# A change to a kernel

A Trainium2 kernel in raw Bass. Each change is traced through the code before it is run; then its result is given, and at the end why.

## The inputs

The reference program's inputs, by name, type and shape:

~~~text
L0_attn_hidden_states: float32 [16, 512, 128]
L0_attn_w_attn: float32 [384, 128]
L0_attn_b_attn: float32 [384]
L0_attn_w_proj: float32 [128, 128]
L0_attn_b_proj: float32 [128]
L0_ffn_Wg: float32 [128, 8]
L0_ffn_bg: float32 [8]
L0_ffn_W1: float32 [8, 128, 512]
L0_ffn_b1: float32 [8, 512]
L0_ffn_W2: float32 [8, 512, 128]
L0_ffn_b2: float32 [8, 128]
L1_attn_w_Q: float32 [128, 128]
L1_attn_w_K: float32 [128, 128]
L1_attn_w_V: float32 [128, 128]
L1_ffn_w_gate: float32 [352, 128]
L1_ffn_w_up: float32 [352, 128]
L1_ffn_w_down: float32 [128, 352]
~~~

## The kernel

This version passes the check below. Parts that the changes do not touch are left out, as marked.

~~~python
from contextlib import ExitStack
import concourse.bass as bass
from concourse import mybir
P = 128
F32 = mybir.dt.float32
BF16 = mybir.dt.bfloat16
U32 = mybir.dt.uint32
I32 = mybir.dt.int32
ALU = mybir.AluOpType
ACT = mybir.ActivationFunctionType
X_AXIS = mybir.AxisListType.X
S = 512
TT = S // P
E = 128
H = 16
D = E // H
G = 4
HG = H // G
VW = 32
PARTS = 3
MAXROW = 96
HALF = P // 2
SLAB = PARTS * D
MAX_ROWS = (MAXROW, 32)
# ... lines 25 to 31 left out
QUADS = G * TT
# ... lines 33 to 37 left out
    def sb(self, name, shape, dt=F32):
        return self.ctx.enter_context(self.nc.sbuf_tensor(name, shape, dt))
    def sem(self, name):
        return self.ctx.enter_context(self.nc.semaphore(name))
def stack_parts(sp, stacks, scratch, g, stacked):
    for which, stack in enumerate(stacks):
# ... lines 44 to 46 left out
            def copy(row, part, step, blocks):
                sp.dma_start(stack[row:row + blocks * D, slots:slots + 2, :].rearrange("p h t -> p (h t)"),
                             bass.AP(scratch.tensor, base + part * P * S, [[step * P * S, blocks], [H * S, D], [1, 2 * S]])
                             ).then_inc(stacked, 16)
# ... lines 51 to 65 left out
NE = 8
FC = 4
HID = 352
CHUNKS = [(c, min(P, HID - c)) for c in range(0, HID, P)]
BLOCK = 16
# ... lines 71 to 74 left out
class Quantiser:
    def __init__(self, nc, tmp, step, rows, nblocks):
        self.nc, self.step, self.rows, self.nblocks = nc, step, rows, nblocks
        self.amax, self.scale, self.over_scale, self.inv = (tmp["scales"][0:rows, k, 0:nblocks] for k in range(4))
        self.q, self.c = (tmp[name][0:rows, 0:nblocks * BLOCK] for name in ("quotient", "rounder"))
        self.tmp = tmp
    def blocks(self, a):
        return a.rearrange("p (b k) -> p b k", k=BLOCK)
    def over(self, per_block):
        return per_block.unsqueeze(2).broadcast_to([self.rows, self.nblocks, BLOCK])
    def largest(self, src, part=0, parts=1):
        n = self.nblocks // parts
        return self.nc.vector.tensor_reduce(self.amax[:, part * n:(part + 1) * n], src.rearrange("p (b k) -> p b k", k=BLOCK),
                                            X_AXIS, ALU.max, apply_absolute_value=True)
    def divisor(self, dve, base):
        dve.wait_ge(self.step, (base + 1))
        self.nc.vector.tensor_scalar(self.over_scale, self.amax, SIXTH_AND_MORE, 1e-12, ALU.mult, ALU.max
                                     ).then_inc(self.step, 1)
    def inverse(self, dve, base):
        dve.wait_ge(self.step, (base + 2))
        self.nc.vector.reciprocal(self.inv, self.over_scale).then_inc(self.step, 1)
    def quotient(self, dve, base, src):
        dve.wait_ge(self.step, (base + 3))
        self.nc.vector.tensor_tensor(self.blocks(self.q), self.blocks(src), self.over(self.inv), ALU.mult).then_inc(self.step, 1)
    def sizes(self, act, base, sized):
        act.wait_ge(self.step, (base + 4))
        self.nc.scalar.activation(self.c, self.q, ACT.Abs, scale=UP).then_inc(sized, 1)
    def sizes_by_bits(self, dve, base, sized, n):
        dve.wait_ge(self.step, (base + 4))
        self.nc.vector.tensor_scalar(self.c.bitcast(I32), self.q.bitcast(I32), 0x7FFFFFFF, None, ALU.bitwise_and).then_inc(sized, 1)
        dve.wait_ge(sized, 2 * n + 1)
        self.nc.vector.tensor_scalar(self.c, self.c, UP, None, ALU.mult).then_inc(sized, 1)
    def raised(self, dve, sized, n):
        dve.wait_ge(sized, n)
        self.nc.vector.scalar_tensor_tensor(self.q, self.c, LEAST, self.q, ALU.max, ALU.add).then_inc(self.step, 1)
    def lowered(self, dve, base, rounded):
        dve.wait_ge(self.step, (base + 5))
        self.nc.vector.scalar_tensor_tensor(self.q, self.c, LEAST, self.q, ALU.max, ALU.subtract).then_inc(rounded, 1)
    def scales(self, eng, base, scaled):
        eng.wait_ge(self.step, (base + 1))
        eng.tensor_scalar(self.scale, self.amax, -1.0 / 6.0, -1e-12, ALU.mult, ALU.min).then_inc(scaled, 1)
    def dequantised(self, eng, dst):
        return eng.tensor_tensor(self.blocks(dst), self.blocks(self.q), self.over(self.scale), ALU.mult)
# ... lines 118 to 125 left out
ST = STEP * TT
TILE = 256
LANES = 4
# ... lines 129 to 133 left out
class Uses:
    def __init__(self, NB, middle, end, ring_of, first, last, ahead, only, pairs):
        self.NB, self.ahead, self.only = NB, ahead, only
        self.at = {}
# ... lines 138 to 141 left out
        for s in range(first, last):
            for j in range(HG):
                if j == HG // 2:
                    if self.max_quad(s) is not None and pairs:
                        for pair in range(2):
                            use("s", ("max", self.max_quad(s), pair))
# ... lines 148 to 154 left out
                use(ring_of[key[0]], key)
    def max_quad(self, s):
        return s if 0 <= s < QUADS * self.NB else None
    def exp_quad(self, s):
# ... lines 159 to 167 stand in the diff
def routed_rows(NB):
    return NB * S + TILE
def expert_tiles(NB):
    most = 2 * NB * S // TILE + NE - 1
# ... lines 172 to 174 left out
def layer_zero(nc, m, psum, dram, NB):
    wqk, wv, x = m["wqk0"], m["wv0"], m["x"]
    ident, ident_bf = m["ident"], m["ident_bf"]
    s_banks, t_banks, pv_bank = psum[0:S_BANKS], psum[S_BANKS:S_BANKS + T_BANKS], psum[7]
    scratch = dram["scratch"]
    LN = 7
    F = 12
# ... lines 182 to 187 left out
    MIDDLE = [("rowmax", g, 4 * g + 6) for g in range(G)] + [("out", g, F + 4 * g + 6) for g in range(G)] + [
        ("xnT", 0, -18), ("attnT", 0, F + 20), ("x2T", 0, F + 29)]
    END = [("v", 0, -3), ("qk", 0, -14), ("qk", 1, -13), ("proj", 0, F + 21), ("gate", 0, F + 31), ("rank", 0, F + 36),
           ("count", 0, F + 39)]
    ACT_WORK = [("normalise2", 0, F + 26), ("normalise2", 1, F + 27), ("ratio", 0, F + 34)]
    DVE_WORK = [("clear_keys", 0, -25), ("key_rows", 0, -22), ("first_normalise", 0, -21), ("second_keys", 0, -20),
# ... lines 194 to 196 left out
    POOL_WORK = [("split_max", g, 4 * g + 4) for g in range(G)]
# ... lines 198 to 201 left out
    SP_WORK = [("max_out", g, 4 * g + 7) for g in range(G)] + [("parts", 0, -11), ("parts", 1, -9)]
# ... lines 203 to 212 left out
    FIRST, LAST = -30, QUADS * (NB - 1) + F + 40
    uses = Uses(NB, MIDDLE, END, RING, FIRST, LAST, F, ONLY, False)
    at, due = uses.at, uses.due
# ... lines 216 to 218 left out
    with ExitStack() as ctx:
        mem = Mem(nc, ctx)
        sb = lambda name, shape, dt=F32: mem.sb("l0_" + name, shape, dt)
        sem = lambda name: mem.sem("l0_" + name)
        q_stack, k_stack, v_aug = m["q_stack"], m["k_stack"], m["v_aug"]
        probs = sb("probs", [P, PSLOTS, S])
        stats, mean_var, rstd = sb("stats", [P, TT, 6]), sb("mean_var", [P, TT, 2]), sb("rstd", [P, 4, TT])
        xn, xnT = sb("xn", [P, TT, E]), sb("xnT", [P, S])
# ... lines 227 to 232 left out
        oT, recip, attn = sb("oT", [P, S]), sb("recip", [P, TT * HG]), sb("attn", [P, 2, TT, E])
# ... lines 234 to 239 left out
        gap, ratio, total, share = sb("gap", [P, ST]), sb("ratio", [P, ST]), sb("total", [P, ST]), sb("share", [P, ST, 2])
        selected, placed = sb("selected", [P, ST, 2, NE]), sb("placed", [P, ST, 2, NE])
        either, place = sb("either", [P, ST, NE], BF16), sb("place", [P, ST, NE])
        in_step, before = sb("in_step", [P, NE]), sb("before", [P, NE], BF16)
# ... lines 244 to 250 left out
        count, tiles, ends = sb("count", [P, NE]), sb("tiles", [P, NE]), sb("ends", [P, NE])
# ... lines 252 to 254 left out
        s_mm, s_read, t_mm, t_read = sem("s_mm"), sem("s_read"), sem("t_mm"), sem("t_read")
# ... lines 256 to 265 left out
        const, step, ratio_ready, slot_ready = sem("const"), sem("step"), sem("ratio_ready"), sem("slot_ready")
        scattered = [sem(f"scattered{i}") for i in range(4)]
        table, filled = sem("table"), sem("filled")
# ... lines 269 to 398 left out
                nc.gpsimd.tensor_tensor(r, var, m["minus_half"][:, 0:TT], ALU.pow).then_inc(step_, 1)
# ... lines 400 to 523 left out
            def t_bank(key):
                p = at[key]
                if p >= T_BANKS:
                    pe.wait_ge(t_read, p - T_BANKS + 1)
                return t_banks[p % T_BANKS]
# ... lines 529 to 1001 left out
def experts(nc, m, psum, dram, NB):
    ident = m["ident"]
# ... lines 1004 to 1010 left out
    with ExitStack() as ctx:
        mem = Mem(nc, ctx)
        sb = lambda name, shape, dt=F32: mem.sb("experts_" + name, shape, dt)
        sem = lambda name: mem.sem("experts_" + name)
# ... lines 1015 to 1021 left out
        fp4_tmp = {"scales": sb("fp4_scales", [P, 4, HID // BLOCK]), "quotient": sb("fp4_quotient", [P, HID]),
                   "rounder": sb("fp4_rounder", [P, HID])}
        loaded = [sem(f"loaded{k}") for k in range(LANES)]
        stored = [sem(f"stored{k}") for k in range(LANES)]
# ... lines 1026 to 1116 left out
        def _(dve):
# ... lines 1118 to 1140 left out
            def upper_constants(i):
                stack = (*m["k_stack"], *m["q_stack"])[i]
# ... lines 1143 to 1147 left out
            for j in range(-2, NJ):
# ... lines 1149 to 1153 left out
                if j >= 0:
                    e = dve.value_load(m["tile_expert"][0:1, j:j + 1], min_val=0, max_val=NE - 1)
                    dve.wait_ge(y_mm, j + 1)
                    if turn_of(j) is not None:
                        _, _, cols, rows_, dst = turns[turn_of(j)]
                        nc.vector.tensor_copy(dst, y_bank[j % 2][0:cols, TILE:TILE + rows_])
                    if j >= LANES:
                        dve.wait_ge(stored[j % LANES], 16 * (j // LANES))
                    nc.vector.tensor_tensor(y[j % LANES][:, :, :], y_bank[j % 2][:, 0:TILE].rearrange("p (s e) -> p s e", s=SUB),
                                            m["b2"][:, e, :].unsqueeze(1).broadcast_to([P, SUB, E]), ALU.add).then_inc(y_ready, 1)
# ... lines 1164 to 1167 left out
def layer_one(nc, m, psum, dram, NB, out):
    wqk, wv, x = m["wqk1"], m["wv1"], m["x"]
    ident, ident_bf = m["ident"], m["ident_bf"]
    s_pairs, t_banks, pv_bank = m["bank_pairs"], psum[4:4 + T_BANKS_1], psum[7]
    scratch = dram["scratch"]
    NC = len(CHUNKS)
# ... lines 1174 to 1196 stand in the diff
    with ExitStack() as ctx:
        mem = Mem(nc, ctx)
        sb = lambda name, shape, dt=F32: mem.sb("l1_" + name, shape, dt)
        sem = lambda name: mem.sem("l1_" + name)
        q_stack, k_stack, v_aug = m["q_stack"], m["k_stack"], m["v_aug"]
        probs = sb("probs", [P, PSLOTS, S])
        stats, mean_var, rstd = sb("stats", [P, TT, 6]), sb("mean_var", [P, TT, 2]), sb("rstd", [P, 4, TT])
        xn, xnT = sb("xn", [P, TT, E]), sb("xnT", [P, S])
# ... lines 1205 to 1210 left out
        oT, recip, attn = sb("oT", [P, S]), sb("recip", [P, TT * HG]), sb("attn", [P, 2, TT, E])
        slot_now, chosen_rows = sb("slot_now", [P, TT * 2], I32), sb("chosen_rows", [P, TT * 2, E])
        stats4, mean_var4, rstd4 = sb("stats4", [P, TT, 6]), sb("mean_var4", [P, TT, 2]), sb("rstd4", [P, 4, TT])
        xn4, xq, xqT = sb("xn4", [P, TT * E]), sb("xq", [P, TT * E]), sb("xqT", [P, S])
        h, hq, hqT = sb("h", [P, TT * HID]), sb("hq", [P, TT * HID]), sb("hqT", [P, NC, S])
        result = sb("result", [P, 2, S])
        x_scales, h_scales = sb("x_scales", [P, 4, S // BLOCK]), sb("h_scales", [P, 4, TT * HID // BLOCK])
        s_mm, s_read, t_mm, t_read = sem("s_mm"), sem("s_read"), sem("t_mm"), sem("t_read")
        stats_done, ln_step, xn_ready = sem("stats_done"), sem("ln_step"), sem("xn_ready")
        split_step, parts_out = sem("split_step"), sem("parts_out")
        stacked = [sem(f"stacked{g}") for g in range(G)]
        rowmax_step, max_rows = sem("rowmax_step"), sem("max_rows")
        pv_done, oT_ready, recip_done, x_done = sem("pv_done"), sem("oT_ready"), sem("recip_done"), sem("x_done")
        slot_copied, gathered, combined = sem("slot_copied"), sem("gathered"), sem("combined")
        stats4_done, ln4_step, xn4_ready = sem("stats4_done"), sem("ln4_step"), sem("xn4_ready")
        x_step, x_scaled, x_sized, x_rounded, x_quant = sem("x_step"), sem("x_scaled"), sem("x_sized"), sem("x_rounded"), sem("x_quant")
        h_step, h_scaled, h_sized, h_rounded, h_quant = sem("h_step"), sem("h_scaled"), sem("h_sized"), sem("h_rounded"), sem("h_quant")
# ... lines 1228 to 1233 stand in the diff
            return at[(kind, QUADS * b + TT * g + TT - 1, HG - 1 if kind == "exp" else 1)] + 1
        @block.sync
        def _(sp):
            def stack(b, g):
                sp.wait_ge(parts_out, 32 * (b + 1))
                if b >= 2:
                    sp.wait_ge(t_mm, group_end("exp", b - 2, g))
                stack_parts(sp, (q_stack[b % 2], k_stack[b % 2]), scratch, g, stacked[g])
            def parts(b, which):
# ... lines 1243 to 1245 left out
                dst = bass.AP(scratch.tensor, which * PARTS * P * S, [[S, P], [P * S, PARTS], [1, S]])
                sp.dma_start(dst, qk_parts[which][:, :, :]).then_inc(parts_out, 16)
            def max_out(b, g):
                sp.wait_ge(t_read, at[("rowmax", b, g)] + 1)
                stack_max(sp, q_stack[b % 2], rowmaxT, g, max_rows)
            def store(b):
# ... lines 1252 to 1257 stand in the diff
                        max_out(b, k)
                    if kind == "parts":
                        parts(b, k)
                    if kind == "stack":
# ... lines 1262 to 1269 stand in the diff
                if k == 0:
                    if b >= 1:
                        pool.wait_ge(gathered, 16 * 2 * TT * b)
                        pool.wait_ge(combined, 3 * b)
# ... lines 1274 to 1278 left out
            def combine(b, part):
                pair = chosen_rows[:, :, :].rearrange("p (t k) e -> p t k e", k=2)
# ... lines 1281 to 1284 left out
                else:
                    pool.wait_ge(combined, 3 * b + 1)
                    nc.gpsimd.tensor_tensor(pair[:, :, 0, :], pair[:, :, 0, :], pair[:, :, 1, :], ALU.add).then_inc(combined, 1)
                    pool.wait_ge(combined, 3 * b + 2)
                    xb = x[:, b, :].rearrange("p (t e) -> p t e", t=TT)
                    nc.gpsimd.tensor_tensor(xb, xb, pair[:, :, 0, :], ALU.add).then_inc(combined, 1)
# ... lines 1291 to 1299 left out
                nc.gpsimd.tensor_tensor(r, var, m["minus_half"][:, 0:TT], ALU.pow).then_inc(ln_step, 1)
# ... lines 1301 to 1317 left out
            def split(b, which):
# ... lines 1319 to 1330 left out
            def split_max(b, g):
                n = b * G + g
                src, parts, rest = rowmax[:, g % 2, :], rowmax_parts, rowmax_rest
# ... lines 1334 to 1345 left out
            def add_x(b):
# ... lines 1347 to 1349 left out
            def factors4(b):
# ... lines 1351 to 1357 left out
                nc.gpsimd.tensor_tensor(r, var, m["minus_half"][:, 0:TT], ALU.pow).then_inc(ln4_step, 1)
# ... lines 1359 to 1377 left out
            def add_down(b):
                pool.wait_ge(t_read, at[("down", b, 1)] + 1)
                nc.gpsimd.tensor_tensor(result[:, b % 2, :], result[:, b % 2, :], x[:, b, :], ALU.add).then_inc(added, 1)
            for s in slots:
                for kind, b, k in due(POOL_WORK, s):
# ... lines 1383 to 1398 left out
                    if kind == "xscales":
                        if b >= 1:
                            pool.wait_ge(x_quant, b)
                        xw.scales(pool, QUANT_STEPS * b, x_scaled)
                    if kind == "xq":
                        scaled_x(b)
                    if kind == "hscales":
                        if b >= 1:
                            pool.wait_ge(h_quant, b)
                        hw.scales(pool, QUANT_STEPS * b, h_scaled)
                    if kind == "hq":
# ... lines 1410 to 1415 stand in the diff
            def s_pair(key):
                p = at[key]
                if p >= S_PAIRS:
                    pe.wait_ge(s_read, p - S_PAIRS + 1)
                return s_pairs[p % S_PAIRS]
            def t_bank(key):
                p = at[key]
                if p >= T_BANKS_1:
                    pe.wait_ge(t_read, p - T_BANKS_1 + 1)
                return t_banks[p % T_BANKS_1]
            def scores_for_max(a, pair):
# ... lines 1427 to 1491 left out
            def gate(b, t):
# ... lines 1493 to 1495 left out
                nc.tensor.matmul(bank[:, 0:HID], xqT[:, t * P:(t + 1) * P], m["w_in_T"][:, 0, :],
                                 start=True, stop=True).then_inc(t_mm, 1)
            def up(b, k):
                pair = s_pair(("up", b, k))
                for i in range(2):
                    t = 2 * k + i
                    last = nc.tensor.matmul(pair[:, i * S:i * S + HID], xqT[:, t * P:(t + 1) * P], m["w_in_T"][:, 1, :],
                                            start=True, stop=True)
                last.then_inc(s_mm, 1)
            def turned_hq(b, k):
                c, r = CHUNKS[k]
                if k == 0:
                    pe.wait_ge(h_quant, b + 1)
                bank = t_bank(("turn", b, k))
                for t in range(TT):
                    last = nc.tensor.transpose(bank[0:r, t * P:(t + 1) * P], hq[:, t * HID + c:t * HID + c + r], ident[:, :])
                last.then_inc(t_mm, 1)
            def down(b, half):
                if half == 0:
                    pe.wait_ge(t_read, at[("turn", b, NC - 1)] + 1)
                bank = t_bank(("down", b, half))
                for i in range(TT // 2):
                    t = half * TT // 2 + i
                    for k, (c, r) in enumerate(CHUNKS):
# ... lines 1520 to 1525 stand in the diff
                    if j == HG // 2:
                        if a is not None:
                            for pair in range(2):
                                scores_for_max(a, pair)
                        for kind, b, k in due(MIDDLE, s):
                            if kind == "xnT":
                                turned_rows(b)
                            if kind == "rowmax":
                                turned_max(b, k)
                            if kind == "xqT":
# ... lines 1536 to 1541 stand in the diff
                    probs_v(uses.exp_quad(s - 1))
                for kind, b, k in due(END, s):
                    if kind == "out":
                        turned_out(b, k)
                    if kind == "qk":
                        project(b, k)
                    if kind == "v":
                        values(b)
                    if kind == "gate":
                        gate(b, k)
                    if kind == "up":
# ... lines 1553 to 1558 stand in the diff
                act.wait_ge(t_mm, at[key] + 1)
                return t_banks[at[key] % T_BANKS_1]
            def exp(a, j):
                bank = written(("exp", a, j))
                if a >= 2:
                    act.wait_ge(pv_done, a - 1)
                nc.scalar.activation(probs[:, (a * HG + j) % PSLOTS, :], bank[:, :], ACT.Exp, scale=SCALE).then_inc(t_read, 1)
            def read(kind, b, k):
                bank = written((kind, b, k))
                if kind == "xnT":
                    if b >= 1:
                        act.wait_ge(t_mm, at[("v", b - 1, 0)] + 1)
                        act.wait_ge(t_mm, at[("qk", b - 1, 1)] + 1)
                    nc.scalar.copy(xnT[:, :], bank[:, :]).then_inc(t_read, 1)
                if kind == "qk":
                    if b >= 1:
                        act.wait_ge(split_step, 8 * b - 4 + 4 * k)
                    nc.scalar.activation(qk_f[k][:, :], bank[:, :], ACT.Identity, bias=0.0).then_inc(t_read, 1)
                if kind == "v":
                    if b >= 2:
                        act.wait_ge(pv_done, QUADS * (b - 1))
                    nc.scalar.copy(v_aug[b % 2][:, :, :, 0:D], bank[:, :].rearrange("p (t h d) -> p t h d", t=TT, h=H)
                                   ).then_inc(t_read, 1)
                if kind == "rowmax":
                    if b > 0 or k > 0:
                        act.wait_ge(max_rows, 16 * MAX_DMAS * (b * G + k))
                    nc.scalar.copy(rowmaxT[:, :], bank[:, :].bitcast(BF16)[0:PARTS * HG * TT, 0:P]).then_inc(t_read, 1)
                if kind == "xqT":
                    if b >= 1:
                        act.wait_ge(s_mm, at[("up", b - 1, 1)] + 1)
                    nc.scalar.copy(xqT[:, :], bank[:, :]).then_inc(t_read, 1)
                if kind == "gate":
                    if b >= 1:
                        act.wait_ge(h_rounded, b)
                    nc.scalar.activation(h[:, k * HID:(k + 1) * HID], bank[:, 0:HID], ACT.Silu).then_inc(t_read, 1)
                if kind == "turn":
                    c, r = CHUNKS[k]
                    if b >= 1:
                        act.wait_ge(t_mm, at[("down", b - 1, 1)] + 1)
                    nc.scalar.copy(hqT[0:r, k, :], bank[0:r, :]).then_inc(t_read, 1)
                if kind == "down":
# ... lines 1600 to 1605 stand in the diff
                if n >= 1:
                    act.wait_ge(s_mm, at[("out", *divmod(n - 1, G))] + 1)
                nc.scalar.copy(oT[:, :], pv_bank[:, :]).then_inc(oT_ready, 1)
            def normalise4(b):
                act.wait_ge(ln4_step, LN * (b + 1))
                if b >= 1:
                    act.wait_ge(x_rounded, b)
                for t in range(TT):
# ... lines 1614 to 1619 stand in the diff
                        for kind, b, k in due(MIDDLE, s):
                            if RING[kind] == "t":
                                read(kind, b, k)
                    if j == 1 and uses.exp_quad(s - 2) is not None and uses.exp_quad(s - 2) % TT == TT - 1:
                        take_out(*divmod(uses.exp_quad(s - 2) // TT, G))
                    if uses.exp_quad(s) is not None:
                        exp(uses.exp_quad(s), j)
                for kind, b, k in due(END, s):
                    if RING[kind] == "t":
                        read(kind, b, k)
                for kind, b, k in due(ACT_WORK, s):
                    if kind == "normalise4":
                        normalise4(b)
                    if kind == "xsizes":
# ... lines 1634 to 1639 stand in the diff
                dve.wait_ge(s_mm, at[key] + 1)
                return s_pairs[at[key] % S_PAIRS]
            def take_max(a, pair):
                b, quad = divmod(a, QUADS)
                g, t = divmod(quad, TT)
                banks = written(("max", a, pair))
                if t == 0 and pair == 0 and b * G + g >= 2:
                    dve.wait_ge(rowmax_step, 4 * (b * G + g - 1))
                largest = rowmax[:, g % 2, :].rearrange("p (k i t) -> p i k t", k=2, t=TT)[:, pair, :, TT - 1 - t]
                nc.vector.tensor_reduce(largest, banks[:, :].rearrange("p (k n) -> p k n", k=2), X_AXIS, ALU.max).then_inc(s_read, 1)
            def read(kind, b, k):
                bank = written((kind, b, k))
                if kind == "out":
# ... lines 1653 to 1655 left out
                    if n >= 1:
                        dve.wait_ge(s_read, at[("out", *divmod(n - 1, G))] + 1)
                    nc.vector.reciprocal(r, o[:, :, :, D]).then_inc(recip_done, 1)
                    dve.wait_ge(recip_done, n + 1)
                    if k == 0 and b >= 2:
                        dve.wait_ge(x_done, b - 1)
                    dst = attn[:, b % 2, :, k * HG * D:(k + 1) * HG * D].rearrange("p t (j d) -> p t j d", j=HG)
                    nc.vector.tensor_tensor(dst, o[:, :, :, 0:D], r.unsqueeze(3).broadcast_to([P, TT, HG, D]),
                                            ALU.mult).then_inc(s_read, 1)
                if kind == "up":
                    tiles = h[:, 2 * k * HID:2 * (k + 1) * HID]
                    each = tiles.rearrange("p (t n) -> p t n", t=2)
                    dve.wait_ge(t_read, at[("gate", b, 2 * k + 1)] + 1)
                    nc.vector.tensor_tensor(each, each, bank[:, :].rearrange("p (t n) -> p t n", t=2)[:, :, 0:HID],
                                            ALU.mult).then_inc(s_read, 1)
                    dve.wait_ge(s_read, at[("up", b, k)] + 1)
                    if k == 0 and b >= 1:
                        dve.wait_ge(h_scaled, b)
# ... lines 1674 to 1679 stand in the diff
                    dve.wait_ge(done, 2 * b)
                dve.wait_ge(*ready)
                for t in range(TT):
                    last = nc.vector.bn_stats(into[:, t, :], x[:, b, t * E:(t + 1) * E])
                last.then_inc(done, 1)
                dve.wait_ge(done, 2 * b + 1)
# ... lines 1686 to 1691 stand in the diff
                        take_max(uses.max_quad(s), pair)
                for kind, b, k in due(END, s):
                    if RING[kind] == "s":
                        read(kind, b, k)
                for kind, b, k in due(DVE_WORK, s):
                    xb, hb = QUANT_STEPS * b, QUANT_STEPS * b
                    if kind == "stats":
                        statistics(b, stats_done, (combined, 3 * (b + 1)), stats, mean_var, (ln_step, LN * b))
                    if kind == "stats4":
                        statistics(b, stats4_done, (x_done, b + 1), stats4, mean_var4, (ln4_step, LN * b))
                    if kind == "xlargest":
# ... lines 1703 to 1705 left out
                        xw.largest(xn4[:, :]).then_inc(x_step, 1)
                        xw.divisor(dve, xb)
                    if kind == "xquotient":
                        xw.inverse(dve, xb)
                        if b >= 1:
                            dve.wait_ge(t_mm, at[("xqT", b - 1, 0)] + 1)
                        xw.quotient(dve, xb, xn4[:, :])
                    if kind == "xraised":
                        xw.raised(dve, x_sized, b + 1)
                    if kind == "xlowered":
                        xw.lowered(dve, xb, x_rounded)
                    if kind == "hinverse":
                        hw.divisor(dve, hb)
                        hw.inverse(dve, hb)
                    if kind == "hquotient":
                        if b >= 1:
                            dve.wait_ge(t_mm, at[("turn", b - 1, NC - 1)] + 1)
                        hw.quotient(dve, hb, h[:, :])
                    if kind == "hraised":
# ... lines 1725 to 1730 stand in the diff
        dram = dict(ins)
        dram["rows_in"] = nc.dram_tensor("rows_in", [NE * routed_rows(NB) + spare_tiles(NB) * TILE, E], F32, kind="Internal").ap()
        dram["rows_out"] = nc.dram_tensor("rows_out", [expert_tiles(NB), TILE, E], F32, kind="Internal").ap()
        dram["b1_by_expert"] = dram["b1"].rearrange("p (e c) -> p e c", e=NE)
        dram["scratch"] = nc.dram_tensor("scratch", [2, PARTS, P, S], BF16, kind="Internal").ap()
        m = {
            "x": mem.sb("x_res", [P, NB, S]),
            "ident": mem.sb("ident", [P, P]), "ident_bf": mem.sb("ident_bf", [P, P], BF16),
            "mask_rows_q": mem.sb("mask_rows_q", [P, S], BF16), "mask_rows_k": mem.sb("mask_rows_k", [P, P], BF16),
            "minus_half": mem.sb("minus_half", [P, 8]),
# ... lines 1741 to 1745 left out
            "w_in_T": mem.sb("w_in_T", [P, 2, HID]), "w_down_T": mem.sb("w_down_T", [P, len(CHUNKS), E]),
# ... lines 1747 to 1797 left out
~~~

## The check

Each version is built for the chip and then run in the instruction-level simulator with its race detector on. The run must end, and the outputs must be finite and agree with the reference within bounds. A version can fail by a data race, a semaphore race, a deadlock, NaN or inf, wrong values, a read of memory that it has not written, or a refusal by the build. The simulator fills memory that was never written with NaN and refuses most reads of bytes that still belong to an earlier tile. The race detector takes semaphore waits and drains, with what follows from them, as order. Queue order serves between TensorE's matmuls and transposes, except in the row-tile case below; on another engine it does not order a compute instruction's write after an earlier compute instruction's read, whatever the distance. It also counts as data races, when nothing orders them, two engines on one PSUM bank and 32-partition quadrant, reads included; two matmuls from different row tiles of one tiling mode into one bank and quadrant; and two Pool instructions in which different Q7 cores both read or both write the same 16 partitions, the cores being counted from each operand's start partition. A wait on an engine's compute instruction covers its earlier compute instructions. Most reads of SBUF or PSUM bytes last written under another tensor's name are refused, padding included.

## Change 1, to the kernel above

~~~diff
--- before.py
+++ after.py
@@ -159,9 +159,9 @@
         return self.max_quad(s - self.ahead)
     def due(self, table, s):
         found = []
-        for kind, k, offset in table:
+        for kind, k, offset, *batches in table:
             b, rest = divmod(s - offset, QUADS)
-            if rest == 0 and 0 <= b < self.NB and b in self.only.get(kind, (b,)):
+            if rest == 0 and 0 <= b < self.NB and b in self.only.get(kind, (b,)) and (not batches or b in batches[0]):
                 found.append((kind, b, k))
         return found
 ROUTE_STEPS = 13
@@ -1174,23 +1174,52 @@
     LN = 7
     F = AHEAD
     RING = {"xnT": "t", "qk": "t", "v": "t", "rowmax": "t", "out": "s",
-            "xqT": "t", "gate": "t", "up": "s", "turn": "t", "down": "t"}
+            "xqT": "t", "gate": "t", "up": "s", "turn": "t", "down": "t",
+            "last_xqT": "t", "last_gate": "t", "last_up": "s", "last_turn": "t", "last_down": "s"}
+    LAST_ONE, LATE = {NB - 1}, {NB - 2}
+    EARLY, FULL, THIRD = set(range(NB - 2)), set(range(NB - 3)), {NB - 3}
     MIDDLE = [("rowmax", g, 4 * g + 6) for g in range(G)] + [
-        ("xnT", 0, -15), ("xqT", 0, F + 32)] + [("turn", k, F + 44) for k in range(NC)]
-    END = [("out", g, F + 4 * g + 6) for g in range(G)] + [("v", 0, 0), ("qk", 0, -9), ("qk", 1, -8)] + [("gate", t, F + 33) for t in range(2)] + [("up", 0, F + 33)] + [
-        ("gate", t, F + 33) for t in range(2, TT)] + [("up", 1, F + 33), ("down", 0, F + 45), ("down", 1, F + 53)]
-    ACT_WORK = [("normalise4", 0, F + 24), ("xsizes", 0, F + 27), ("hsizes", 0, F + 36)]
-    DVE_WORK = [("stats", 0, -20), ("stats4", 0, F + 22), ("xlargest", 0, F + 25), ("xquotient", 0, F + 26),
-                ("xraised", 0, F + 28), ("xlowered", 0, F + 29), ("hinverse", 0, F + 34), ("hquotient", 0, F + 35),
-                ("hraised", 0, F + 37), ("hlowered", 0, F + 38)]
+        ("xnT", 0, -15), ("xqT", 0, F + 32, EARLY), ("xqT", 0, F + 25, LATE)]
+    MIDDLE += [("turn", k, at_, batches) for at_, batches in ((F + 44, FULL), (F + 41, THIRD), (F + 30, LATE)) for k in range(NC)]
+    MIDDLE += [("last_xqT", i, F + 22 + i, LAST_ONE) for i in range(2)]
+    MIDDLE += [("last_turn", (i, k), F + 25 + 2 * i, LAST_ONE) for i in range(2) for k in range(NC)]
+    END = [("out", g, F + 4 * g + 6) for g in range(G)] + [("v", 0, 0), ("qk", 0, -9), ("qk", 1, -8)] + [
+        (kind, k, at_, batches) for at_, batches in ((F + 33, EARLY), (F + 25, LATE))
+        for kind, k in (("gate", 0), ("gate", 1), ("up", 0), ("gate", 2), ("gate", 3), ("up", 1))]
+    END += [("down", 0, F + 45, FULL), ("down", 1, F + 53, FULL), ("down", 0, F + 42, THIRD), ("down", 1, F + 43, THIRD),
+            ("down", 0, F + 31, LATE), ("down", 1, F + 32, LATE)]
+    END += [(kind, k, F + 22 + i, LAST_ONE) for i in range(2)
+            for kind, k in (("last_gate", 2 * i), ("last_gate", 2 * i + 1), ("last_up", i))]
+    END += [("last_down", i, F + 26 + i, LAST_ONE) for i in range(2)]
+    ACT_WORK = [
+        ("normalise4", 0, F + 24, EARLY), ("xsizes", 0, F + 27, EARLY), ("hsizes", 0, F + 36, EARLY),
+        ("normalise4", 0, F + 21, LATE), ("xsizes", 0, F + 22, LATE), ("hsizes", 0, F + 26, LATE),
+        ("last_warm", 0, F + 17, LAST_ONE), ("last_normalise", 0, F + 20, LAST_ONE)]
+    ACT_WORK += [("last_xsizes", i, F + 20, LAST_ONE) for i in range(2)] + [("last_hsizes", i, F + 23 + i, LAST_ONE) for i in range(2)]
+    DVE_WORK = [("stats", 0, -20), ("stats4", 0, F + 22, EARLY), ("xlargest", 0, F + 25, EARLY),
+                ("xquotient", 0, F + 26, EARLY), ("xraised", 0, F + 28, EARLY), ("xlowered", 0, F + 29, EARLY),
+                ("hinverse", 0, F + 34, EARLY), ("hquotient", 0, F + 35, EARLY), ("hraised", 0, F + 37, EARLY),
+                ("hlowered", 0, F + 38, EARLY)]
+    DVE_WORK += [("stats4", 0, F + 20, LATE), ("xlargest", 0, F + 22, LATE), ("xquotient", 0, F + 22, LATE),
+                 ("xraised", 0, F + 23, LATE), ("xlowered", 0, F + 23, LATE), ("hinverse", 0, F + 26, LATE),
+                 ("hquotient", 0, F + 26, LATE), ("hraised", 0, F + 27, LATE), ("hlowered", 0, F + 27, LATE)]
+    DVE_WORK += [("last_add", 0, F + 19, LAST_ONE), ("stats4", 0, F + 19, LAST_ONE), ("last_normalise", 1, F + 20, LAST_ONE)]
+    DVE_WORK += [(kind, i, at_ + gap * i, LAST_ONE) for i in range(2)
+                 for kind, at_, gap in (("last_x", F + 20, 0), ("last_h", F + 22, 1))]
+    DVE_WORK += [("last_xq", i, F + 21, LAST_ONE) for i in range(2)] + [("last_hq", i, F + 24 + i, LAST_ONE) for i in range(2)]
     POOL_WORK = [("split_max", g, 4 * g + 5) for g in range(G)]
     POOL_WORK += [("gather", k, -30 + (0, 1, 3, 4)[k // 2]) for k in range(2 * TT)]
     POOL_WORK += [("combine", 0, -22), ("combine", 1, -21), ("factors", 0, -19), ("normalise", 0, -17),
-                  ("split", 0, -8), ("split", 1, -7), ("add_x", 0, F + 21), ("factors4", 0, F + 23),
-                  ("xscales", 0, F + 26), ("xq", 0, F + 30), ("hscales", 0, F + 34), ("hq", 0, F + 39), ("add_down", 0, F + 55)]
+                  ("split", 0, -8), ("split", 1, -7), ("add_x", 0, F + 21, EARLY), ("add_x", 0, F + 19, LATE),
+                  ("factors4", 0, F + 23, EARLY), ("factors4", 0, F + 21, LATE), ("factors4", 0, F + 20, LAST_ONE)]
+    POOL_WORK += [("xscales", 0, F + 26, EARLY), ("xq", 0, F + 30, EARLY), ("hscales", 0, F + 34, EARLY), ("hq", 0, F + 39, EARLY),
+                  ("add_down", 0, F + 55, FULL), ("add_down", 0, F + 45, THIRD)]
+    POOL_WORK += [("xscales", 0, F + 23, LATE), ("xq", 0, F + 24, LATE), ("hscales", 0, F + 26, LATE), ("hq", 0, F + 28, LATE),
+                  ("add_down", 0, F + 33, LATE), ("last_hq", 0, F + 25, LAST_ONE)]
     SP_WORK = [("max_out", g, 4 * g + 7) for g in range(G)] + [("parts", 0, -6), ("parts", 1, -5)]
-    SP_WORK += [("stack", g, (-4, -2, 1, 5)[g]) for g in range(G)] + [("store", 0, F + 56)]
-    FIRST, LAST = -30, QUADS * NB + F + 41
+    SP_WORK += [("stack", g, (-4, -2, 1, 5)[g]) for g in range(G)] + [("store", 0, F + 56, FULL), ("store", 0, F + 46, THIRD), ("store", 0, F + 34, LATE)]
+    SP_WORK += [("last_store", i, F + 28 + i, LAST_ONE) for i in range(2)]
+    FIRST, LAST = -30, QUADS * (NB - 1) + F + 41
     uses = Uses(NB, MIDDLE, END, RING, FIRST, LAST, F, {}, True)
     at, due = uses.at, uses.due
     slots = range(FIRST, LAST)
@@ -1228,6 +1257,18 @@
         added, stored = sem("added"), [sem("stored0"), sem("stored1")]
         xw = Quantiser(nc, {"scales": x_scales, "quotient": xq, "rounder": xn4}, x_step, P, S // BLOCK)
         hw = Quantiser(nc, {"scales": h_scales, "quotient": hq, "rounder": h}, h_step, P, TT * HID // BLOCK)
+        last_x_step, last_x_scaled, last_x_sized, last_x_rounded, last_x_quant = (
+            [sem(f"last_x_{n}{i}") for i in range(2)] for n in ("step", "scaled", "sized", "rounded", "quant"))
+        last_h_step, last_h_scaled, last_h_sized, last_h_rounded, last_h_quant = (
+            [sem(f"last_h_{n}{i}") for i in range(2)] for n in ("step", "scaled", "sized", "rounded", "quant"))
+        last_xn_ready, last_stored = [sem(f"last_xn_ready{i}") for i in range(2)], sem("last_stored")
+        warm = sb("warm", [P, 1])
+        half_of = lambda a, i: a[:, i * (a.shape[-1] // 2):(i + 1) * (a.shape[-1] // 2)]
+        nx, nh = S // BLOCK // 2, TT * HID // BLOCK // 2
+        last_xw = [Quantiser(nc, {"scales": x_scales[:, :, i * nx:(i + 1) * nx], "quotient": half_of(xq, i),
+                                  "rounder": half_of(xn4, i)}, last_x_step[i], P, nx) for i in range(2)]
+        last_hw = [Quantiser(nc, {"scales": h_scales[:, :, i * nh:(i + 1) * nh], "quotient": half_of(hq, i),
+                                  "rounder": half_of(h, i)}, last_h_step[i], P, nh) for i in range(2)]
         block = ctx.enter_context(nc.Block())
         of_batch = lambda a, b: a[:, b * 2 * TT:(b + 1) * 2 * TT]
         def group_end(kind, b, g):
@@ -1252,6 +1293,10 @@
                 sp.wait_ge(added, b + 1)
                 sp.dma_start(out[b].rearrange("(t p) e -> p t e", p=P),
                              result[:, b % 2, :].rearrange("p (t e) -> p t e", t=TT)).then_inc(stored[b % 2], 16)
+            def last_store(b, i):
+                sp.wait_ge(s_read, at[("last_down", b, i)] + 1)
+                sp.dma_start(out[b].rearrange("(t p) e -> p t e", p=P)[:, 2 * i:2 * i + 2, :],
+                             half_of(result[:, b % 2, :], i).rearrange("p (t e) -> p t e", t=2)).then_inc(last_stored, 16)
             for s in slots:
                 for kind, b, k in due(SP_WORK, s):
                     if kind == "max_out":
@@ -1262,8 +1307,11 @@
                         stack(b, k)
                     if kind == "store":
                         store(b)
-            for done in stored:
-                sp.wait_ge(done, 16 * NB // 2)
+                    if kind == "last_store":
+                        last_store(b, k)
+            for b in (NB - 2, NB - 3):
+                sp.wait_ge(stored[b % 2], 16 * (b // 2 + 1))
+            sp.wait_ge(last_stored, 32)
         @block.gpsimd
         def _(pool):
             def gather(b, k):
@@ -1410,6 +1458,10 @@
                         scaled_h(b)
                     if kind == "add_down":
                         add_down(b)
+                    if kind == "last_hq":
+                        pool.wait_ge(last_h_scaled[k], 1)
+                        pool.wait_ge(last_h_rounded[k], 1)
+                        last_hw[k].dequantised(pool, half_of(hq, k)).then_inc(last_h_quant[k], 1)
             pool.wait_ge(gathered, 16 * 2 * TT * NB)
         @block.tensor
         def _(pe):
@@ -1520,6 +1572,43 @@
                         last = nc.tensor.matmul(bank[:, i * P:(i + 1) * P], hqT[0:r, k, t * P:(t + 1) * P],
                                                 m["w_down_T"][0:r, k, :], start=k == 0, stop=k == NC - 1)
                 last.then_inc(t_mm, 1)
+            def last_turned_xq(b, i):
+                pe.wait_ge(last_x_quant[i], 1)
+                bank = t_bank(("last_xqT", b, i))
+                for t in range(2):
+                    last = nc.tensor.transpose(bank[:, t * P:(t + 1) * P], xq[:, (2 * i + t) * E:(2 * i + t + 1) * E], ident[:, :])
+                last.then_inc(t_mm, 1)
+            def last_gate(b, t):
+                if t % 2 == 0:
+                    pe.wait_ge(t_read, at[("last_xqT", b, t // 2)] + 1)
+                bank = t_bank(("last_gate", b, t))
+                nc.tensor.matmul(bank[:, 0:HID], xqT[:, t * P:(t + 1) * P], m["w_in_T"][:, 0, :],
+                                 start=True, stop=True).then_inc(t_mm, 1)
+            def last_up(b, i):
+                pair = s_pair(("last_up", b, i))
+                for j in range(2):
+                    t = 2 * i + j
+                    last = nc.tensor.matmul(pair[:, j * S:j * S + HID], xqT[:, t * P:(t + 1) * P], m["w_in_T"][:, 1, :],
+                                            start=True, stop=True)
+                last.then_inc(s_mm, 1)
+            def last_turned_hq(b, i, k):
+                c, r = CHUNKS[k]
+                if k == 0:
+                    pe.wait_ge(last_h_quant[i], 1)
+                bank = t_bank(("last_turn", b, (i, k)))
+                for j in range(2):
+                    t = 2 * i + j
+                    last = nc.tensor.transpose(bank[0:r, j * P:(j + 1) * P], hq[:, t * HID + c:t * HID + c + r], ident[:, :])
+                last.then_inc(t_mm, 1)
+            def last_down(b, i):
+                pe.wait_ge(t_read, at[("last_turn", b, (i, NC - 1))] + 1)
+                pair = s_pair(("last_down", b, i))
+                for j in range(2):
+                    t = 2 * i + j
+                    for k, (c, r) in enumerate(CHUNKS):
+                        last = nc.tensor.matmul(pair[:, j * P:(j + 1) * P], hqT[0:r, k, t * P:(t + 1) * P],
+                                                m["w_down_T"][0:r, k, :], start=k == 0, stop=k == NC - 1)
+                last.then_inc(s_mm, 1)
             for s in slots:
                 e, a = uses.exp_quad(s), uses.max_quad(s)
                 for j in range(HG):
@@ -1536,6 +1625,10 @@
                                 turned_xq(b)
                             if kind == "turn":
                                 turned_hq(b, k)
+                            if kind == "last_xqT":
+                                last_turned_xq(b, k)
+                            if kind == "last_turn":
+                                last_turned_hq(b, *k)
                     if e is not None:
                         scores_for_exp(e, j)
                 if uses.exp_quad(s - 1) is not None:
@@ -1553,6 +1646,12 @@
                         up(b, k)
                     if kind == "down":
                         down(b, k)
+                    if kind == "last_gate":
+                        last_gate(b, k)
+                    if kind == "last_up":
+                        last_up(b, k)
+                    if kind == "last_down":
+                        last_down(b, k)
         @block.scalar
         def _(act):
             def written(key):
@@ -1600,6 +1699,17 @@
                     if b >= 2:
                         act.wait_ge(stored[b % 2], 16 * (b // 2))
                     nc.scalar.copy(result[:, b % 2, k * S // 2:(k + 1) * S // 2], bank[:, 0:S // 2]).then_inc(t_read, 1)
+                if kind == "last_xqT":
+                    act.wait_ge(s_mm, at[("up", b - 1, 1)] + 1)
+                    nc.scalar.copy(xqT[:, 2 * k * P:(2 * k + 2) * P], bank[:, 0:2 * P]).then_inc(t_read, 1)
+                if kind == "last_gate":
+                    act.wait_ge(h_rounded, b)
+                    nc.scalar.activation(h[:, k * HID:(k + 1) * HID], bank[:, 0:HID], ACT.Silu).then_inc(t_read, 1)
+                if kind == "last_turn":
+                    i, chunk = k
+                    c, r = CHUNKS[chunk]
+                    act.wait_ge(t_mm, at[("down", b - 1, 1)] + 1)
+                    nc.scalar.copy(hqT[0:r, chunk, 2 * i * P:(2 * i + 2) * P], bank[0:r, 0:2 * P]).then_inc(t_read, 1)
             def take_out(b, g):
                 act.wait_ge(pv_done, QUADS * b + (g + 1) * TT)
                 n = b * G + g
@@ -1614,6 +1724,13 @@
                     last = nc.scalar.activation(xn4[:, t * E:(t + 1) * E], x[:, b, t * E:(t + 1) * E], ACT.Identity,
                                                 bias=rstd4[:, 3, t:t + 1], scale=rstd4[:, 1, t:t + 1])
                 last.then_inc(xn4_ready, 1)
+            def last_normalise(b):
+                act.wait_ge(ln4_step, LN * (b + 1))
+                act.wait_ge(x_rounded, b)
+                for t in range(2):
+                    last = nc.scalar.activation(xn4[:, t * E:(t + 1) * E], x[:, b, t * E:(t + 1) * E], ACT.Identity,
+                                                bias=rstd4[:, 3, t:t + 1], scale=rstd4[:, 1, t:t + 1])
+                last.then_inc(last_xn_ready[0], 1)
             for s in slots:
                 for j in range(HG):
                     if j == HG // 2:
@@ -1634,6 +1751,14 @@
                         xw.sizes(act, QUANT_STEPS * b, x_sized)
                     if kind == "hsizes":
                         hw.sizes(act, QUANT_STEPS * b, h_sized)
+                    if kind == "last_warm":
+                        nc.scalar.activation(warm[:, :], m["minus_half"][:, 0:1], ACT.Silu)
+                    if kind == "last_normalise":
+                        last_normalise(b)
+                    if kind == "last_xsizes":
+                        last_xw[k].sizes(act, 0, last_x_sized[k])
+                    if kind == "last_hsizes":
+                        last_hw[k].sizes(act, 0, last_h_sized[k])
         @block.vector
         def _(dve):
             def written(key):
@@ -1674,6 +1799,19 @@
                     last = hw.largest(tiles, k, 2)
                     if k == 1:
                         last.then_inc(h_step, 1)
+                if kind == "last_up":
+                    tiles = half_of(h, k)
+                    each = tiles.rearrange("p (t n) -> p t n", t=2)
+                    dve.wait_ge(t_read, at[("last_gate", b, 2 * k + 1)] + 1)
+                    nc.vector.tensor_tensor(each, each, bank[:, :].rearrange("p (t n) -> p t n", t=2)[:, :, 0:HID],
+                                            ALU.mult).then_inc(s_read, 1)
+                    dve.wait_ge(s_read, at[("last_up", b, k)] + 1)
+                    dve.wait_ge(h_scaled, b)
+                    last_hw[k].largest(tiles).then_inc(last_h_step[k], 1)
+                if kind == "last_down":
+                    dve.wait_ge(stored[b % 2], 16 * (b // 2))
+                    dst = half_of(result[:, b % 2, :], k)
+                    nc.vector.tensor_tensor(dst, bank[:, 0:2 * P], half_of(x[:, b, :], k), ALU.add).then_inc(s_read, 1)
             def statistics(b, done, ready, into, mean_var_, factors_used):
                 if b >= 1:
                     dve.wait_ge(*factors_used)
@@ -1686,6 +1824,50 @@
                 for t in range(TT):
                     last = nc.vector.bn_aggr(mean_var_[:, t, :], into[:, t, :])
                 last.then_inc(done, 1)
+            def last_add(b):
+                dve.wait_ge(s_read, at[("out", b, G - 1)] + 1)
+                nc.vector.tensor_tensor(x[:, b, :], x[:, b, :], attn[:, b % 2, :, :].rearrange("p t e -> p (t e)"),
+                                        ALU.add).then_inc(x_done, 1)
+            def last_normalise(b):
+                dve.wait_ge(ln4_step, LN * (b + 1))
+                dve.wait_ge(x_rounded, b)
+                for t in range(2, TT):
+                    last = nc.vector.tensor_scalar(xn4[:, t * E:(t + 1) * E], x[:, b, t * E:(t + 1) * E],
+                                                   rstd4[:, 1, t:t + 1], rstd4[:, 3, t:t + 1], ALU.mult, ALU.add)
+                last.then_inc(last_xn_ready[1], 1)
+            def last_x(b, i):
+                w, src = last_xw[i], half_of(xn4, i)
+                dve.wait_ge(last_xn_ready[i], 1)
+                dve.wait_ge(x_quant, b)
+                w.largest(src).then_inc(last_x_step[i], 1)
+                w.divisor(dve, 0)
+                w.scales(dve, 0, last_x_scaled[i])
+                w.inverse(dve, 0)
+                dve.wait_ge(t_mm, at[("xqT", b - 1, 0)] + 1)
+                w.quotient(dve, 0, src)
+            def last_xq(b, i):
+                w = last_xw[i]
+                w.raised(dve, last_x_sized[i], 1)
+                w.lowered(dve, 0, last_x_rounded[i])
+                dve.wait_ge(last_x_scaled[i], 1)
+                dve.wait_ge(last_x_rounded[i], 1)
+                w.dequantised(dve, half_of(xq, i)).then_inc(last_x_quant[i], 1)
+            def last_h(b, i):
+                w, src = last_hw[i], half_of(h, i)
+                w.divisor(dve, 0)
+                dve.wait_ge(h_quant, b)
+                w.scales(dve, 0, last_h_scaled[i])
+                w.inverse(dve, 0)
+                dve.wait_ge(t_mm, at[("turn", b - 1, NC - 1)] + 1)
+                w.quotient(dve, 0, src)
+            def last_hq(b, i):
+                w = last_hw[i]
+                w.raised(dve, last_h_sized[i], 1)
+                w.lowered(dve, 0, last_h_rounded[i])
+                if i == 1:
+                    dve.wait_ge(last_h_scaled[i], 1)
+                    dve.wait_ge(last_h_rounded[i], 1)
+                    w.dequantised(dve, half_of(hq, i)).then_inc(last_h_quant[i], 1)
             for s in slots:
                 if uses.max_quad(s) is not None:
                     for pair in range(2):
@@ -1725,6 +1907,18 @@
                         hw.raised(dve, h_sized, b + 1)
                     if kind == "hlowered":
                         hw.lowered(dve, hb, h_rounded)
+                    if kind == "last_add":
+                        last_add(b)
+                    if kind == "last_normalise":
+                        last_normalise(b)
+                    if kind == "last_x":
+                        last_x(b, k)
+                    if kind == "last_xq":
+                        last_xq(b, k)
+                    if kind == "last_h":
+                        last_h(b, k)
+                    if kind == "last_hq":
+                        last_hq(b, k)
 def build(nc, ins, out, NB):
     with ExitStack() as ctx:
         mem = Mem(nc, ctx)
~~~

### Trace

1. The hunks in order.
- `due` takes an optional fourth table field, a batch set.
- The layer-one tables give batches NB-2 and NB-3 earlier slots and give batch NB-1 its own `last_*` kinds. RING grows and LAST drops by 16.
- Declarations: 23 semaphores, `warm` [P,1], and half-width Quantisers over `x_scales`, `h_scales`, `xq`, `xn4`, `hq` and `h`.
- SP: `last_store` and new final waits.
- Pool: `last_hq` for half 0.
- PE: `last_turned_xq`, `last_gate`, `last_up`, `last_turned_hq`, `last_down`, and their dispatch.
- ACT: three reads, `last_normalise`, `last_warm`, sizes.
- DVE: `last_up` and `last_down` reads, `last_add`, `last_normalise`, `last_x`, `last_xq`, `last_h`, `last_hq`, and their dispatch.

2. `due`: a three-field row gives `batches == []`, so layer zero is unchanged. A four-field row tests `b in batches[0]`. The Uses constructor's use of the tables is partly left out. The visible `use(ring_of[key[0]], key)` takes whole keys, so a tuple k such as ("last_turn", b, (0, 2)) is hashable and matches `at[("last_turn", b, (i, NC - 1))]`.

3. Does LAST cut anything off? Let o = s - (16(NB-1)+F), so the loop ends with o = 40.
- NB-4: down 1 at 5, add_down 7, store 8.
- NB-3: gate/up 1, hinverse 2, hquotient 3, hsizes 4, hraised 5, hlowered 6, hq 7, turn 9, down 10 and 11, add_down 13, store 14.
- NB-2: add_x 3, stats4 4, factors4 and normalise4 5, xlargest, xquotient and xsizes 6, xraised, xlowered and xscales 7, xq 8, xqT, gate and up 9, h work 10 and 11, hq 12, turn 14, down 15 and 16, store 18.
- NB-1: out g=3 at 18, stores 28 and 29.

All fit.

4. Do two batches collide in the compressed middle?
- Slot 9 MIDDLE holds xqT(NB-2), then turn(NB-3), the same order on PE and ACT. The turn needs hq, done at 7.
- ACT gate(NB-2) waits `h_rounded, b`, met by hlowered(NB-3) at 6.
- up(NB-2) on DVE waits `h_scaled, b`, scaled at 2.
- hquotient(NB-2) at 10 waits `t_mm` of turn(NB-3, NC-1) at 9, so `hq` is not overwritten under PE.
- The hqT write at 14 waits for down(NB-3,1), issued at 11.
- result parity: down(NB-2) waits `stored[b % 2], 16 * (b // 2)`, which includes the store of NB-4.

Every producer lies in an earlier slot, or in the same slot ahead of its consumer.

5. Is `x_done` now a semaphore race, with Pool and DVE both incrementing it? Pool makes NB-1 increments and DVE's `last_add` makes one. DVE has already passed `(x_done, b + 1)` in stats4 of NB-2, value NB-1, so every Pool increment precedes its own. The wait for NB needs all of them. No lower wait can be met early by DVE's increment.

6. `last_add` writes `x[:, b, :]`. Earlier readers are the first statistics on DVE and the Pool normalise. It waits `s_read` of out(b,3), which follows `s_mm` from PE. PE reached that product through the projections made from the normalised rows. The exact xn wait stands in unprinted lines, and the data chain xn, xnT, q/k, scores, out runs through printed waits only in part. `attn` is DVE's own write, covered by the same wait.

7. `last_normalise`: ACT writes tiles 0 and 1 and increments `last_xn_ready[0]`; DVE writes tiles 2 and 3 and increments `[1]`. DVE's `rstd4[:, 1]` mult then `rstd4[:, 3]` add equals ACT's scale and bias. Both wait `ln4_step, LN*(b+1)` and `x_rounded, b`. The latter follows lowered(NB-2), the last reader of `xn4` as rounder. The pointer scalars share one dtype.

8. x half, counts by hand. largest makes step[i] 1, divisor 2; `scales` waits 1 and increments scaled; inverse makes 3, quotient 4. ACT sizes waits 4, sized becomes 1, raised makes 5, lowered waits 5 and makes rounded 1. dequantised waits scaled and rounded. Could Pool still be reading the old scale when DVE writes it? `dve.wait_ge(x_quant, b)` stands before largest. Could PE still read `xq`? `t_mm` of xqT(b-1) stands before quotient. Blocks: nx = 512/16/2 = 16 and 256 columns, which agree.

9. h half: nh = 1408/16/2 = 44, 704 columns, two 352-wide tiles. `last_up` waits the second gate's `t_read`, then its own `s_read`, then `h_scaled, b`, before writing amax. `last_h` waits `h_quant, b` before the scale and the turn's `t_mm` before `hq`. Pool's half 0 and DVE's half 1 touch disjoint columns of both `hq` and `h_scales`. DVE does not rewrite half 0 after `last_h_rounded[0]`.

10. Is there a cycle in the tail? DVE 20 needs ACT's normalise at 20, which needs Pool's factors4 at 20, which needs stats4 at 19. ACT lists normalise before xsizes, so `last_x(0)` can proceed. DVE 21 then quantises both halves. PE 22 turns and gates half 0, and DVE 22 runs `last_up`, then `last_h(0)`. ACT sizes at 23, DVE rounds at 24, Pool finishes at 25, and PE turns (0,k) in MIDDLE of 25. Half 1: h at 23, sizes at 24, DVE finishes at 25, turn and down at 27. No edge points forward in the slots.

11. PSUM: `last_down` now takes an s pair. `s_pair` waits `s_read` for the previous holder and DVE waits `s_mm`. Outputs are 128 columns each at 0 and 128, one bank. Each three-chunk group closes before the next `start`, so clearing bits loses no partial sum, as the Trainium skill's "PSUM — Partial Sum Buffer" page explains. DVE reads only 0:256, all written. Its other input is in SBUF, so only one tensor input comes from PSUM.

12. PE operands: `last_gate(0)` waits last_xqT 0, `last_gate(2)` waits last_xqT 1, and `last_up` follows them on PE. `last_down(i)` waits the third turn's read, so chunk rows 128, 128 and 96 of half i are present. ACT's half-1 hqT writes avoid half-0 columns.

13. Stores: half i of result is token tiles 2i and 2i+1, matching `[:, 2 * i:2 * i + 2, :]`. `last_down` waits `stored` of NB-3 before writing. The final waits cover both parities: `16 * (b // 2 + 1)` for NB-2 and NB-3. `last_stored` needs 32, the full count of both DMAs, as the Trainium skill's "DMA: Bandwidth & Descriptors" page requires.

14. `last_warm` reads `minus_half`, a constant that layer zero already uses, and writes `warm`, which nothing reads. Size and semaphore growth are small: one column and 23 semaphores. `scales` on DVE uses the same `tensor_scalar` form on SBUF.

15. Weighing: no fault was found. The riskiest new access is DVE rewriting scale, quotient and `x` in place of Pool. It is closed by `dve.wait_ge(x_quant, b)`, `dve.wait_ge(h_quant, b)` and the `x_done` order in step 5. What remains uncertain lies in left-out lines such as the body of factors4 and the rest of Uses. The forecast is that the version passes.

Verdict before the run: it passes the check (chance of passing: 86 in 100).

### Result

The version passed the check. It also gave the right result on a Trainium2 chip.

## Why change 1 passed

A near version deadlocked:

~~~text
DeadlockException: Deadlock detected!
simulate(): machine quiescent with 26 timeline(s) still parked — deadlock:
  Core 0: DVE waits for PE, PE waits for ACT, ACT waits for DVE.
  Core 0: DVE is stuck at I-44217 (EventSemaphore, just before kernel.py:98): l1_t_mm (Sem173) is 1275 and must be >= 1281. PE I-37423 (Matmult, kernel.py:1496) would add 1, but PE is stuck at it; 38 more instructions would add to it.
  Core 0: PE is stuck at I-37423 (Matmult, kernel.py:1496): l1_t_read (Sem174) is 1272 and must be >= 1273. ACT I-41765 (Activation, kernel.
~~~

From that version to this one (the hunks that bear on the fault; one other is left out):

~~~diff
--- before.py
+++ after.py
@@ -1178,8 +1178,8 @@
             "last_xqT": "t", "last_gate": "t", "last_up": "s", "last_turn": "t", "last_down": "s"}
     LAST_ONE, LATE = {NB - 1}, {NB - 2}
-    EARLY, NOT_LAST = set(range(NB - 2)), set(range(NB - 1))
+    EARLY, FULL, THIRD = set(range(NB - 2)), set(range(NB - 3)), {NB - 3}
     MIDDLE = [("rowmax", g, 4 * g + 6) for g in range(G)] + [
         ("xnT", 0, -15), ("xqT", 0, F + 32, EARLY), ("xqT", 0, F + 25, LATE)]
-    MIDDLE += [("turn", k, F + 44, EARLY) for k in range(NC)] + [("turn", k, F + 30, LATE) for k in range(NC)]
+    MIDDLE += [("turn", k, at_, batches) for at_, batches in ((F + 44, FULL), (F + 41, THIRD), (F + 30, LATE)) for k in range(NC)]
     MIDDLE += [("last_xqT", i, F + 22 + i, LAST_ONE) for i in range(2)]
     MIDDLE += [("last_turn", (i, k), F + 25 + 2 * i, LAST_ONE) for i in range(2) for k in range(NC)]
@@ -1187,5 +1187,6 @@
         (kind, k, at_, batches) for at_, batches in ((F + 33, EARLY), (F + 25, LATE))
         for kind, k in (("gate", 0), ("gate", 1), ("up", 0), ("gate", 2), ("gate", 3), ("up", 1))]
-    END += [("down", 0, F + 45, EARLY), ("down", 1, F + 53, EARLY), ("down", 0, F + 31, LATE), ("down", 1, F + 32, LATE)]
+    END += [("down", 0, F + 45, FULL), ("down", 1, F + 53, FULL), ("down", 0, F + 42, THIRD), ("down", 1, F + 43, THIRD),
+            ("down", 0, F + 31, LATE), ("down", 1, F + 32, LATE)]
     END += [(kind, k, F + 22 + i, LAST_ONE) for i in range(2)
             for kind, k in (("last_gate", 2 * i), ("last_gate", 2 * i + 1), ("last_up", i))]
~~~

The easiest place to break is the overlap of batches NB-3 and NB-2. Count slots as o = s - (16(NB-1)+F). DVE runs `hquotient` of NB-2 at o = 10 and first waits `t_mm` for `at[("turn", b - 1, NC - 1)] + 1`. The row `(F + 41, THIRD)` puts that turn at 9.

The near version had `("turn", k, F + 44, EARLY)`, hence 12. DVE, stuck just before `quotient`'s `tensor_tensor`, needs `t_mm` 1281 and sees 1275. The six missing increments fit slot 11's last exp score, slot 12's first two, then three turns. PE needs `t_read` 1273, the read of slot 11's first score, since `psum[4:4 + T_BANKS_1]` below `psum[7]` allows at most three banks. ACT is likely in `hsizes` of NB-2 at 10, waiting for the quotient that DVE withholds; the message is cut there. So the cycle closes.

The near `down` row would also have put down(NB-3, 1) at 21, while ACT's read of turn(NB-2) at 14 waits for it: a second cycle, not run. `("down", 1, F + 43, THIRD)` gives 11.

The rule comes from the code and the message: each engine runs its slots in order, so a wait must not name work that can only follow it.

The trace in hindsight. The forecast was right. Step 4 decided it: "hquotient(NB-2) at 10 waits `t_mm` of turn(NB-3, NC-1) at 9", and the hqT write at 14 waits for a down "issued at 11". Both recount from 41-32 and 43-32, and both are the edges that the near version reverses. Recomputed slots, the 23 semaphores, 44 blocks, 704 columns and step counts agree. Step 15 ranked DVE's rewriting of Pool's buffers as riskiest, though the near run points to the slot order of step 4. Step 2 left part of Uses open, step 6 the exact xn wait, and step 15 the factors4 body; the pass settles these for the checker.

To carry over. When one batch of a software-pipelined schedule is moved earlier, recount in absolute slots every wait it makes on the previous batch, such as buffer reuse, and confirm that the awaited work comes no later in the slot order.
